# A change to a kernel

A Trainium2 kernel in raw Bass. Each change is traced through the code before it is run; then its result is given, and at the end why.

## The inputs

From the reference program:

~~~python
kernel_name = 'mk_vit_tower_d1_tok_img256_r4_ecae91'
~~~

The reference program's inputs, by name, type and shape:

~~~text
x: float32 [32, 64, 64, 1]
L0_tok_p_w: float32 [3, 32]
L0_tok_p_b: float32 [32]
L0_tok_fw1: float32 [4, 32, 32, 12, 12, 2]
L0_tok_fw2: float32 [4, 32, 32, 12, 12, 2]
L0_tok_w_w: float32 [4, 32, 32]
L0_tok_w_b: float32 [4, 32]
L0_tok_bn_g: float32 [4, 32]
L0_tok_bn_b: float32 [4, 32]
L0_tok_q_w: float32 [32, 1]
L0_tok_q_b: float32 [1]
L0_attn_W_qkv: float32 [192, 64]
L0_attn_b_qkv: float32 [192]
L0_attn_kln_w: float32 [16, 1, 4]
L0_attn_kln_b: float32 [16, 1, 4]
L0_attn_vln_w: float32 [16, 1, 4]
L0_attn_vln_b: float32 [16, 1, 4]
L0_attn_W_proj: float32 [64, 64]
L0_attn_b_proj: float32 [64]
L0_ffn_Wr: float32 [64, 64]
L0_ffn_br: float32 [64]
L0_ffn_W1: float32 [64, 64, 128]
L0_ffn_b1: float32 [64, 128]
L0_ffn_W2: float32 [64, 128, 64]
L0_ffn_b2: float32 [64, 64]
~~~

## The kernel

This version passes the check below. Parts that the changes do not touch are left out, as marked.

~~~python
import concourse.bass as bass
from concourse import mybir
from contextlib import ExitStack
import numpy as np
B, S, CH, LAYERS = 32, 64, 32, 4
QG, JN = 4, 8
KX, KY = 24, 12
KG = KX // QG
GM = KG * KY * 2
NPIX = S * S
CW = 512
NC = NPIX // CW
YF = KY * 2
XB = 4
MK = 6
MSTEPS = KG * KY // MK
EPS = 1e-5
EXPERTS, TOKENS = 64, B * S
SLOT_TILES = 2 * TOKENS // 128 + EXPERTS
PCOLS = 128 + 3
def constants():
    f = np.float64
# ... lines 23 to 53 left out
    grid = np.stack([np.repeat(lin, S), np.tile(lin, S), np.ones(NPIX, np.float32)])
    mask = np.kron(np.eye(16), np.ones((4, 4))) / S
    iota = np.tile(np.arange(64), (128, 1))
    tri = np.triu(np.ones((128, 128)), 1)
    pid = np.arange(128)[:, None]
    out = dict(tri=tri, pid=pid, fy=fy.reshape(128, 48), fx=fx.reshape(128, 48), tx=tx.reshape(96, 256), ty=ty.reshape(96, 256),
               ident=np.eye(128), avg=avg, grid=grid, mask=mask, iota=iota,
               f1=f1.reshape(128, 96), f2=f2.reshape(128, 24), gs=gs.reshape(12, GM))
    return {k: np.ascontiguousarray(v.astype(np.float32)) for k, v in out.items()}
def vit_tower(nc, x, lift_w, fw1, fw2, w_w, scales, q_w, q_b, W_qkv, b_qkv, kln_w, kln_b, vln_w, vln_b,
              W_proj, b_proj, Wr, br, wexp, b2, c_tri, c_pid, c_fy, c_fx, c_tx, c_ty, c_ident, c_avg, c_grid, c_mask, c_iota,
              c_f1, c_f2, c_gs,
              slots_x, slots_y, pixels_out, out):
    fp32 = mybir.dt.float32
    ALU = mybir.AluOpType
    ACT = mybir.ActivationFunctionType
    ctx = ExitStack()
    with ctx:
        def sb(name, shape, dt=fp32):
            return ctx.enter_context(nc.sbuf_tensor(name, shape, dt))
        def sem(name):
            return ctx.enter_context(nc.semaphore(name))
        big = sb("big", [128, JN, NPIX])
        modes = sb("modes", [128, B * GM])
        wmode = sb("wmode", [128, CH, GM])
        work = sb("work", [128, 8832])
        xmode = modes[:, :].rearrange("p (b f) -> p b f", b=B)
        z1t = modes[0:96, 0:2048].rearrange("p (s n) -> p s n", s=4)
        vch = work[:, 0:2048].rearrange("p (s n) -> p s n", s=4)
        vt = work[:, 2048:4096].rearrange("p (s n) -> p s n", s=4)
        cy_ = work[:, 4096:5632]
        dx_ = work[:, 5632:7168]
        xj = work[:, 7168:7744]
        xrow = work[0:4, 0:4608]
        xin = work[:, 4608:5632].rearrange("p (n y) -> p n y", n=B // 2)
        xk = work[0:64, 5632:7168]
        xs_ = work[0:96, 7168:7360].rearrange("p (m f) -> p m f", m=8)
        gsum = work[:, 7360:7504]
        f1, f2 = work[:, 7504:7600], work[0:64, 7600:7648].rearrange("p (a f) -> p a f", a=2)
        gspec = work[0:12, 7648:7792]
        typix = modes[0:103, 2048:4096].rearrange("p (s n) -> p s n", s=2)
        z1mix = modes[0:103, 0:2048].rearrange("p (s n) -> p s n", s=4)
        ymode = work[:, 0:4608].rearrange("p (b f) -> p b f", b=B)
        wring = work[:, 4608:7680].rearrange("p (s m c) -> p s m c", s=2, c=128)
        xring = work[:, 7680:8832].rearrange("p (s m t b) -> p s m t b", s=2, m=MK, t=3)
        z1 = work[:, 4608:6144]
        yq = work[:, 6144:6720]
        stats = work[:, 8064:8448].rearrange("p (n s) -> p n s", s=6)
        yp = work[:, 7488:8064]
        yt = work[0:96, 6720:7488]
        wflat = wmode[:, :, :].rearrange("p o f -> p (o f)")
        flat = big[:, :, :].rearrange("p j n -> p (j n)")
        pos = [0]
        def tail(n, rows=128):
            pos[0] += n
            return flat[0:rows, pos[0] - n:pos[0]]
        TT = 16
# ... lines 111 to 120 left out
        before = tail(17 * 64)
# ... lines 122 to 133 left out
        def tailw(n, rows):
            wpos[0] += n
            return modes[0:rows, wpos[0] - n:wpos[0]]
# ... lines 137 to 159 left out
        banks = [ctx.enter_context(nc.psum_tensor(f"bank{i}", [128, 512], fp32)) for i in range(8)]
        PA, PB, PC, PD = banks[0:2], banks[2:4], banks[4:6], banks[6:8]
        consts_in = sem("consts_in")
        zeroed = sem("zeroed")
        a_full, b_full, c_full, d_full = sem("a_full"), sem("b_full"), sem("c_full"), sem("d_full")
        a_free, b_free, c_free, d_free = sem("a_free"), sem("b_free"), sem("c_free"), sem("d_free")
        first_in, rows_in, pix_in = sem("first_in"), sem("rows_in"), [sem("pix_in0"), sem("pix_in1")]
        xs_ready, lmix_ready = sem("xs_ready"), sem("lmix_ready")
        v_ready, v_copied = sem("v_ready"), sem("v_copied")
        v_free = sem("v_free")
        x_sent = sem("x_sent")
        w_in, w_used = sem("w_in"), sem("w_used")
        cur_ready = sem("cur_ready")
        ring_clear = sem("ring_clear")
        exp_dve, exp_act = sem("exp_dve"), sem("exp_act")
        y_done = sem("y_done")
        yq_in, yp_ready = sem("yq_in"), sem("yp_ready")
        stat_done = sem("stat_done")
        bn_chain, bn_mm, bn_sq, bn_done = sem("bn_chain"), sem("bn_mm"), sem("bn_sq"), sem("bn_done")
        pool_past, dve_past, pe_past = sem("pool_past"), sem("dve_past"), sem("pe_past")
# ... lines 180 to 198 left out
        A0, B0, C0, D0 = 2, 2, 2, 14
        AM, AI, AF = MSTEPS, 32, 64
        BI, BF = 32, 64
        CI, CF = 48, 32
        DI, DF = 48, 16
        AL, BL, CL, DL = AM + AI + AF, BI + BF, CI + CF, DI + DF
        GROUPS = SLOT_TILES // 4
        NFIRST = 16 * (5 + 2 * QG)
        NCONST = 16 * (5 * QG + 6 + 1)
        XJ = 16 * QG * QG
        block = ctx.enter_context(nc.Block())
        @block.sync
        def _(sp):
            sp.dma_start(f1, c_f1).then_inc(first_in, 16)
            for a in range(2):
                sp.dma_start(xin[a * 64:(a + 1) * 64], x.rearrange("(n a) x y o -> a x n (y o)", a=2)[a]).then_inc(first_in, 16)
            sp.dma_start(f2, c_f2.rearrange("(a y) f -> y a f", a=2)).then_inc(first_in, 16)
            sp.dma_start(gspec, c_gs).then_inc(first_in, 16)
            sp.wait_ge(zeroed, 5)
            for g in range(QG):
                r = slice(g * CH, (g + 1) * CH)
                sp.dma_start(liftx[g:g + 1, r], lift_w[0:1, :]).then_inc(first_in, 16)
                sp.dma_start(liftg[g * 3:g * 3 + 3, r], lift_w[1:4, :]).then_inc(first_in, 16)
            def load_weights(l):
                for g in range(QG):
                    fw = (fw1, fw2)[g // 2]
                    k0 = (g % 2) * GM
                    sp.dma_start(wmode[g * CH:(g + 1) * CH, :, :], fw[l, :, :, k0:k0 + GM]).then_inc(w_in, 16)
            def send_spectra(l):
                with sp.Fori(0, JN) as j:
                    sp.wait_ge(d_free, D0 + l * DL + DI + j * 2 + 4)
                    for q in range(QG):
                        for g in range(QG):
                            sp.dma_start(xmode[g * CH:(g + 1) * CH, q * JN + j, :],
                                         xj[q * CH:(q + 1) * CH, g * GM:(g + 1) * GM]).then_inc(x_sent, 16)
            def fetch_mixed(j):
                for q in range(QG):
                    for g in range(QG):
                        sp.dma_start(yq[q * CH:(q + 1) * CH, g * GM:(g + 1) * GM],
                                     ymode[g * CH:(g + 1) * CH, q * JN + j, :]).then_inc(yq_in, 16)
            xv = x.rearrange("(q j) (k r) y o -> j k q (r y o)", q=QG, k=4)
            gv = c_grid.rearrange("p (k n) -> k p n", k=4)
            def pixels(j, k):
                sp.dma_start(typix[96:100, k % 2, :], xv[j, k]).then_inc(pix_in[k % 2], 16)
                sp.dma_start(typix[100:103, k % 2, :], gv[k]).then_inc(pix_in[k % 2], 16)
            load_weights(0)
            for q in range(QG):
                r = slice(q * CH, (q + 1) * CH)
                sp.dma_start(params[r, :, r], w_w.rearrange("l c d -> c l d")).then_inc(consts_in, 16)
# ... lines 248 to 251 left out
                sp.dma_start(qcol[r, q:q + 1], q_w).then_inc(consts_in, 16)
            for dst, src in ((fy, c_fy), (fx, c_fx), (tx, c_tx), (ty, c_ty), (ident, c_ident), (avg, c_avg)):
                sp.dma_start(dst[:, :], src).then_inc(consts_in, 16)
            sp.dma_start(qb[:, :], q_b.rearrange("(a c) -> a c", a=1).broadcast_to([128, 1])).then_inc(consts_in, 16)
            sp.wait_ge(xs_ready, 1)
            for m in range(8):
                g, k0 = m // 2, (m % 2) * 3
                sp.dma_start(xrow[g:g + 1, k0 * B * YF:(k0 + 3) * B * YF], xs_[:, m, :]).then_inc(rows_in, 16)
            sp.wait_ge(a_free, A0 + AM + 2)
            fetch_mixed(0)
            pixels(0, 0)
            pixels(0, 1)
            def first_group(j, last):
                if not last:
                    sp.wait_ge(yp_ready, j + 1)
                    fetch_mixed(j + 1)
                for k in range(2):
                    sp.wait_ge(b_full, B0 + j * 4 + k + 1)
                    pixels(j, k + 2)
                if not last:
                    for k in range(2):
                        sp.wait_ge(b_full, B0 + j * 4 + k + 3)
                        pixels(j + 1, k)
            with sp.Fori(0, JN - 1) as j:
                first_group(j, False)
            first_group(JN - 1, True)
            def rest_of_layer(l):
                sp.wait_ge(a_free, A0 + l * AL + AM + 2)
                fetch_mixed(0)
                with sp.Fori(0, JN - 1) as j:
                    sp.wait_ge(yp_ready, l * JN + j + 1)
                    fetch_mixed(j + 1)
            def next_layer(l):
                sp.wait_ge(w_used, l + 1)
                load_weights(l + 1)
                send_spectra(l)
            next_layer(0)
            with sp.Fori(1, LAYERS - 1) as l:
                rest_of_layer(l)
                next_layer(l)
            rest_of_layer(LAYERS - 1)
            sp.wait_ge(bn_done, LAYERS)
            for dst, src in ((wqkv[0:64, :], W_qkv), (wqkv[64:65, :], b_qkv.rearrange("(a n) -> a n", a=1)),
                             (wproj[0:64, :], W_proj), (wproj[64:65, :], b_proj.rearrange("(a n) -> a n", a=1)),
                             (wroute[0:64, :], Wr), (wroute[64:65, :], br.rearrange("(a n) -> a n", a=1)),
                             (b2all, b2), (mask, c_mask), (iota, c_iota), (tri, c_tri), (pid, c_pid)):
                sp.dma_start(dst, src).then_inc(tail_in, 16)
            for n, src in enumerate((kln_w, vln_w, kln_b, vln_b)):
                sp.dma_start(lnwb[:, n * 64:(n + 1) * 64],
                             src.rearrange("h (a o) d -> a (h o d)", a=1).broadcast_to([128, 64])).then_inc(tail_in, 16)
            sp.wait_ge(b_free, B0 + LAYERS * BL - BF + JN * 2 + 2)
            pv = pixels_out.rearrange("(q j) (h r n) -> r q j h n", q=QG, h=2, r=4)
            for r in range(4):
                sp.dma_start(pv[r], proj[r * 32:r * 32 + QG, :, :, :]).then_inc(pixels_sent, 16)
            sp.wait_ge(pixels_sent, 64)
            for q in range(QG):
                sp.dma_start(res[q * 32:(q + 1) * 32, :].rearrange("p (j n) -> p j n", j=JN),
                             pixels_out[q * JN:(q + 1) * JN].rearrange("j (xp n) -> xp j n", xp=32)).then_inc(res_in, 16)
            sp.wait_ge(texp_ready, 1)
            def weights(i, s):
                es = nc.values_load_multi_w_load_instructions(texp[0:1, bass.ds(i * 16 + s * 4, 4)],
                                                              engines=(mybir.EngineType.SP,), min_val=0,
                                                              max_val=EXPERTS - 1)[1]
                for k in range(4):
                    sp.dma_start(wt[:, s, k, :], wexp[bass.ds(es[k], 1), :, :].rearrange("e p n -> (e p) n")).then_inc(wt_in[s], 16)
            def tokens(i, s):
                rows = slots_x[bass.ds((i * 4 + s) * 512, 512), :].rearrange("(k p) n -> p k n", k=4)
                sp.dma_start(xg[:, s, :].rearrange("p (k n) -> p k n", k=4), rows).then_inc(xg_in[s], 16)
# ... lines 320 to 336 left out
        def _(pool):
            pool.memset(params[:, :, :], 0.0).then_inc(zeroed, 1)
            pool.memset(liftx[:, :], 0.0).then_inc(zeroed, 1)
            pool.memset(liftg[:, :], 0.0).then_inc(zeroed, 1)
            pool.memset(liftt[:, :], 0.0).then_inc(zeroed, 1)
            pool.memset(qcol[:, :], 0.0).then_inc(zeroed, 1)
            nz = SLOT_TILES * 64 // 2
            pool.memset(big[:, 0, 0:nz], 0.0).then_inc(zeroed, 1)
            pool.wait_ge(zeroed, 6)
            for h in range(2):
                pool.dma_start(slots_x[h * SLOT_TILES * 64:(h + 1) * SLOT_TILES * 64, :].rearrange("(p r) n -> p (r n)", p=128),
                               big[:, 0, 0:nz]).then_inc(slots_zeroed, 16)
            def mixing(l):
                pool.wait_ge(x_sent, (l + 1) * JN * XJ)
                pool.sem_inc(pool_past, 1)
                pool.memset(work[:, 4608:7680], 0.0).then_inc(ring_clear, 1)
            def regroup(l):
                with pool.Fori(0, JN) as j:
                    pool.wait_ge(yq_in, (l * JN + j + 1) * XJ)
                    pool.wait_ge(d_full, D0 + l * DL + j * 6 - 4)
                    pool.sem_inc(pool_past, 1)
                    pool.tensor_copy(yp.rearrange("p (y k f) -> p k y f", y=KY // 2, k=KX),
                                     yq.rearrange("p (k y f) -> p k y f", k=KX, y=KY // 2)).then_inc(yp_ready, 1)
            with pool.Fori(0, LAYERS - 1) as l:
                mixing(l)
                regroup(l)
            mixing(LAYERS - 1)
            regroup(LAYERS - 1)
            pool.wait_ge(b_free, B0 + LAYERS * BL - BF + JN * 2 + 2)
            fills = ((xt[64:65, :], 1.0), (rt[64:65, :], 1.0), (ones_m[:, :], 1.0), (xgt[64:128, :, :], 0.0),
                     (xgt[64:65, :, :], 1.0), (run[0][:, 0:64], 0.0), (run[1][:, 0:64], 0.0), (before[:, 0:64], 0.0))
            for n, (dst, value) in enumerate(fills):
                if n:
                    pool.wait_ge(ones_set, n)
                pool.memset(dst, value).then_inc(ones_set, 1)
            pool.wait_ge(slots_zeroed, 32)
            pool.wait_ge(slot_ready, 1)
            for k in range(2):
                for t in range(TT):
                    pool.indirect_dma_start(slots_x, bass.IndirectOffsetOnAxis(ap=slot[:, k * TT + t:k * TT + t + 1], axis=0),
                                            xn[:, t * 64:(t + 1) * 64], None).then_inc(scattered, 16)
            def send(i, s):
                pool.wait_ge(yg_ready, i * 2 + s + 3)
                pool.dma_start(slots_y[bass.ds((i * 2 + s) * 512, 512), :].rearrange("(k p) n -> p k n", k=4),
                               yg[:, s, :].rearrange("p (k n) -> p k n", k=4)).then_inc(yg_out[s], 16)
            with pool.Fori(0, GROUPS // 2) as i:
                send(i, 0)
                send(i, 1)
            for s in range(2):
                pool.wait_ge(yg_out[s], GROUPS // 2 * 16)
            for t in range(TT):
                for k in range(2):
                    pool.indirect_dma_start(ysel[k][:, t * 64:(t + 1) * 64], None, slots_y,
                                            bass.IndirectOffsetOnAxis(ap=slot[:, k * TT + t:k * TT + t + 1],
                                                                      axis=0)).then_inc(gathered[t // 8], 16)
        @block.scalar
        def _(act):
            act.wait_ge(consts_in, NCONST)
            def forward(l):
                def apply(j, c):
                    act.wait_ge(v_free, (l * JN + j) * NC + c + 1)
                    act.wait_ge(v_copied, (l * JN + j) * NC + c + 1)
                    act.activation(vch[:, c % 4, :], big[:, j, c * CW:(c + 1) * CW], ACT.Relu, bias=bn[:, 9:10],
                                   scale=bn[:, 8:9]).then_inc(v_ready, 1)
                def cy_out(j, c):
                    act.wait_ge(b_full, B0 + l * BL + BI + j * NC + c + 1)
                    act.activation(cy_.rearrange("p (f x) -> p f x", f=YF)[:, :, c * 8:(c + 1) * 8],
                                   PB[c % 2][:, 0:192].rearrange("p (x f) -> p f x", x=8), ACT.Copy).then_inc(b_free, 1)
                def x_out(j, h):
                    act.wait_ge(d_full, D0 + l * DL + DI + j * 2 + h + 1)
                    dst = xj.rearrange("p (k y r) -> p y k r", k=KX, y=KY)[:, h * 6:h * 6 + 6]
                    act.activation(dst, PD[h][:, 0:288].rearrange("p (y k r) -> p y k r", y=6, k=KX),
                                   ACT.Copy).then_inc(d_free, 1)
                def group(j, last):
                    for c in range(NC):
                        if c < NC - 3:
                            apply(j, c + 3)
                        elif not last:
                            apply(j + 1, c - (NC - 3))
                        if c == 0:
                            act.wait_ge(c_free, C0 + l * CL + CI + j * 4 + 2)
                        cy_out(j, c)
                    act.wait_ge(x_sent, ((l + 1) * JN + j) * XJ)
                    x_out(j, 0)
                    x_out(j, 1)
                for c in range(3):
                    apply(0, c)
                with act.Fori(0, JN - 1) as j:
                    group(j, False)
                group(JN - 1, True)
            def mixing(l):
                act.wait_ge(x_sent, (l + 1) * JN * XJ)
                def xs(k, h):
                    act.wait_ge(a_full, A0 + l * AL + k * 2 + h - 1)
                    src = xmode[:, :, bass.ds(k * YF + h * 12, 12)].rearrange("p b (m r) -> p m r b", r=2)
                    act.activation(xring[:, h, :, 0, :], src[:, :, 1, :], ACT.Copy, scale=-1.0).then_inc(exp_act, 1)
                    act.activation(xring[:, h, :, 1, :], src[:, :, 0, :], ACT.Copy).then_inc(exp_act, 1)
                    act.activation(xring[:, h, :, 2, :], src[:, :, 1, :], ACT.Copy).then_inc(exp_act, 1)
                def y_out(k, h):
                    act.wait_ge(a_full, A0 + l * AL + k * 2 + h + 1)
                    dst = ymode[:, :, bass.ds(k * YF + h * 12, 12)].rearrange("p b m -> p m b")
                    act.activation(dst, PA[h][:, 0:384].rearrange("p (m b) -> p m b", b=B), ACT.Copy).then_inc(a_free, 1)
                xs(0, 0)
                with act.Fori(0, KG - 1) as k:
                    xs(k, 1)
                    y_out(k, 0)
                    xs(k + 1, 0)
                    y_out(k, 1)
                xs(KG - 1, 1)
                y_out(KG - 1, 0)
                y_out(KG - 1, 1)
            def inverse(l):
                def z1_out(j, p):
                    if p == 0:
                        act.wait_ge(d_full, D0 + l * DL + j * 6)
                    act.wait_ge(c_full, C0 + l * CL + j * 6 + p + 1)
                    dst = z1.rearrange("p (x f) -> p x f", f=YF)[:, :, p * 4:p * 4 + 4]
                    act.activation(dst, PC[p % 2][:, 0:256].rearrange("p (x f) -> p x f", f=4),
                                   ACT.Copy).then_inc(c_free, 1)
                def u_out(j, c):
                    full, free, P, base = ((a_full, a_free, PA, A0 + l * AL + AM), (b_full, b_free, PB, B0 + l * BL))[c % 2]
                    act.wait_ge(full, base + j * 4 + c // 2 + 1)
                    act.activation(big[:, j, c * CW:(c + 1) * CW], P[(c // 2) % 2][:, :], ACT.Identity,
                                   bias=cur[:, 128:129]).then_inc(free, 1)
                for p in range(6):
                    z1_out(0, p)
                def group(j, last):
                    for c in range(NC):
                        u_out(j, c)
                        if c >= 4 and c < 7 and not last:
                            z1_out(j + 1, 2 * (c - 4))
                            z1_out(j + 1, 2 * (c - 4) + 1)
                with act.Fori(0, JN - 1) as j:
                    group(j, False)
                group(JN - 1, True)
            def norm(l):
                act.wait_ge(bn_sq, 2 * l + 1)
                act.activation(bn[:, 5:6], bn[:, 4:5], ACT.Sqrt).then_inc(bn_sq, 1)
# ... lines 475 to 482 left out
            mixing(LAYERS - 1)
            act.wait_ge(cur_ready, LAYERS)
            inverse(LAYERS - 1)
            norm(LAYERS - 1)
            act.wait_ge(ring_clear, LAYERS + 1)
            b0 = B0 + LAYERS * BL - BF
            with act.Fori(0, JN) as j:
                for h in range(2):
                    act.wait_ge(v_free, j * NC + (LAYERS - 1) * JN * NC + h * 4 + 8)
                    act.activation(proj[:, j, h, :], PB[h][:, :], ACT.Identity, bias=qbias[:, 0:1]).then_inc(b_free, 1)
            def deviation(n, scale, bias):
                act.wait_ge(var_ready, n)
                act.activation(red3[:, 0:bias], red2[:, 0:bias], ACT.Sqrt, scale=scale).then_inc(std_ready, 1)
            def xt_out(n):
                for b in range(4):
                    act.wait_ge(xt_full, n * 4 + b + 1)
                    act.activation(xt[0:64, b * 512:(b + 1) * 512], (PB + PC)[b][0:64, :], ACT.Copy).then_inc(xt_ready, 1)
            deviation(1, 1.0, TT)
            xt_out(0)
            for b in range(4):
                act.wait_ge(q_full, b + 1)
                act.activation(qt[:, b * 512:(b + 1) * 512], (PC + PD)[b][0:64, :], ACT.Copy).then_inc(qt_ready, 1)
            deviation(2, 1.0 / 3, 512)
            for b in range(2):
# ... lines 507 to 512 left out
            def turned(i, s):
                act.wait_ge(xg_turned, i * 4 + s + 1)
                act.activation(xgt[0:64, s % 2, :], PA[s % 2][0:64, :], ACT.Copy).then_inc(xgt_ready, 1)
            def units(i, s):
                act.wait_ge(hid_full, i * 4 + s + 1)
                act.activation(hid[:, s % 2, :], PB[s % 2][:, :], ACT.Relu).then_inc(hid_ready, 1)
            def group(i, s, last):
                if s < 2 or not last:
                    act.wait_ge(hid_full, i * 4 + s + 1)
                    turned(i + (s + 2) // 4, (s + 2) % 4)
                if s < 3 or not last:
                    act.wait_ge(yg_full, i * 4 + s + 1)
                    units(i + (s + 1) // 4, (s + 1) % 4)
# ... lines 526 to 534 left out
        def _(dve):
# ... lines 536 to 538 left out
            def forward(l):
                with dve.Fori(0, JN) as j:
                    for c in range(NC):
                        dve.wait_ge(a_full, A0 + l * AL + AM + AI + j * NC + c + 1)
                        dve.wait_ge(b_full, B0 + l * BL + BI + j * NC + c - 3)
                        dve.tensor_copy(vt[:, c % 4, :], PA[c % 2][:, :]).then_inc(a_free, 1)
                        dve.tensor_copy(big[:, j, c * CW:(c + 1) * CW], vch[:, c % 4, :]).then_inc(v_copied, 1)
                    dve.wait_ge(d_full, D0 + l * DL + DI + j * 2)
                    for n in range(4):
                        dve.wait_ge(c_full, C0 + l * CL + CI + j * 4 + n + 1)
                        dve.tensor_copy(dx_[:, n * 384:(n + 1) * 384], PC[n % 2][:, 0:384]).then_inc(c_free, 1)
            def mixing(l):
                dve.wait_ge(ring_clear, l + 1)
                dve.wait_ge(w_in, (l + 1) * 64)
                dve.tensor_copy(cur[:, :], params[:, l, :]).then_inc(cur_ready, 1)
                with dve.Fori(0, KG) as k:
                    for h in range(2):
                        dve.wait_ge(a_full, A0 + l * AL + k * 2 + h - 1)
                        for g in range(QG):
                            r = slice(g * CH, (g + 1) * CH)
                            src = wmode[r, :, bass.ds(k * YF + h * 12, 12)].rearrange("p o m -> p m o")
                            dve.tensor_copy(wring[r, h, :, r], src).then_inc(exp_dve, 1)
                dve.wait_ge(exp_dve, (l + 1) * MSTEPS * QG)
                dve.sem_inc(w_used, 1)
            def first_mix():
                dve.wait_ge(a_full, A0 + AM)
                dve.tensor_copy(z1mix[96:103].rearrange("p s (k n) -> p (s k) n", k=4),
                                lmix[:, :].unsqueeze(1).to_broadcast([7, 16, 128])).then_inc(lmix_ready, 1)
                dve.tensor_copy(typix[0:96].rearrange("p s (k n) -> p (s k) n", k=4),
                                ty[:, :].unsqueeze(1).to_broadcast([96, 8, 256])).then_inc(lmix_ready, 1)
            def inverse(l):
                def yt_out(j, n):
                    if n == 0:
                        dve.wait_ge(c_full, C0 + l * CL + j * 6)
                    dve.wait_ge(d_full, D0 + l * DL + j * 6 + n + 1)
                    dve.tensor_copy(yt[:, n * 384:(n + 1) * 384], PD[n][0:96, 0:384]).then_inc(d_free, 1)
                def z1t_out(j, s):
                    dve.wait_ge(d_full, D0 + l * DL + j * 6 + 2 + s + 1)
                    dve.tensor_copy(z1t[:, s, :], PD[s % 2][0:96, :]).then_inc(d_free, 1)
                def take(j, c):
                    free, base = ((a_free, A0 + l * AL + AM), (b_free, B0 + l * BL))[c % 2]
                    dve.wait_ge(free, base + j * 4 + c // 2 + 3)
                    dve.bn_stats(stats[:, bass.ds(j * NC + c, 1), :],
                                 big[:, j, c * CW:(c + 1) * CW]).then_inc(stat_done, 1)
                yt_out(0, 0)
                yt_out(0, 1)
                def group(j, last):
                    z1t_out(j, 0)
                    z1t_out(j, 1)
                    take(j, 0)
                    z1t_out(j, 2)
                    take(j, 1)
                    z1t_out(j, 3)
                    take(j, 2)
                    if not last:
                        yt_out(j + 1, 0)
                    take(j, 3)
                    if not last:
                        yt_out(j + 1, 1)
                    for c in range(4, NC):
                        take(j, c)
                with dve.Fori(0, JN - 1) as j:
                    group(j, False)
                group(JN - 1, True)
            def norm(l):
                n = [0]
                def step(ins):
                    n[0] += 1
                    ins.then_inc(bn_chain, 1)
                    dve.wait_ge(bn_chain, l * 8 + n[0])
# ... lines 609 to 625 left out
            for n, (P, full, free, k) in enumerate(((PA, a_full, a_free, 0), (PA, a_full, a_free, 1),
                                                    (PB, b_full, b_free, 0), (PB, b_full, b_free, 1))):
                dve.wait_ge(full, k + 1)
                dst = xk.rearrange("p (f n a) -> p f n a", f=2 * KX, n=B // 2)[:, :, n * 4:(n + 1) * 4, :]
                dve.tensor_copy(dst, P[k][0:64, 0:384].rearrange("p (n f a) -> p f n a", n=4, f=2 * KX)).then_inc(free, 1)
            dve.wait_ge(c_full, 1)
            dve.tensor_copy(gsum, PC[0][:, 0:GM]).then_inc(c_free, 1)
            dve.wait_ge(c_full, 2)
            dve.tensor_copy(xs_, PC[1][0:96, 0:192].rearrange("p (m f) -> p m f", m=8)).then_inc(c_free, 1)
            dve.wait_ge(c_free, 4)
            dve.sem_inc(xs_ready, 1)
            for n in range(2 * KG):
                k, b = slice((n // 2) * YF, (n // 2 + 1) * YF), slice((n % 2) * 16, (n % 2 + 1) * 16)
                dve.wait_ge(d_full, n + 1)
                dve.tensor_tensor(xmode[:, b, k], PD[n % 2][:, 0:384].rearrange("p (b f) -> p b f", b=16),
                                  gsum[:, k].unsqueeze(1).to_broadcast([128, 16, YF]), ALU.add).then_inc(d_free, 1)
            dve.wait_ge(d_free, 14)
            dve.sem_inc(x_sent, JN * XJ)
            for n in range(2):
                dve.wait_ge(d_full, 13 + n)
                dve.tensor_copy(lmix[:, n * 64:(n + 1) * 64], PD[n][0:7, 0:64]).then_inc(d_free, 1)
            mixing(0)
            first_mix()
            inverse(0)
            norm(0)
            forward(0)
            with dve.Fori(1, LAYERS - 1) as l:
# ... lines 653 to 664 left out
            def step(ins):
                n[0] += 1
                ins.then_inc(tail_chain, 1)
                dve.wait_ge(tail_chain, n[0])
            def spread(a, k):
                return a.unsqueeze(2).to_broadcast([a.shape[0], a.shape[1], k])
            def grouped(a, k):
                return a.rearrange("p (g k) -> p g k", k=k)
            def normalise(src, dst, groups, k, scale, add, turn):
                width = groups * k
                s, c, w = grouped(src, k), grouped(xc[:, 0:width], k), grouped(sq[:, 0:width], k)
# ... lines 676 to 771 left out
            def outputs(i, s, wait=True):
                dve.wait_ge(yg_full, i * 4 + s + 2)
                if wait:
                    dve.wait_ge(yg_out[s % 2], i * 32 + (s // 2) * 16)
                dve.tensor_copy(yg[:, s % 2, :], PC[s % 2][:, 0:256]).then_inc(yg_ready, 1)
# ... lines 777 to 797 left out
        def _(pe):
# ... lines 799 to 814 left out
            for n in range(2 * KG):
                pe.wait_ge(d_free, n + 1)
                pe.matmul(PD[n % 2][:, 0:384], liftx[:, :], xrow[:, n * 384:(n + 1) * 384], start=True,
                          stop=True).then_inc(d_full, 1)
            pe.wait_ge(consts_in, NCONST)
            for n in range(2):
                pe.wait_ge(d_free, 13 + n)
                pe.matmul(PD[n][0:7, 0:64], liftt[:, :], params[:, 0, n * 64:(n + 1) * 64], start=True,
                          stop=True).then_inc(d_full, 1)
            def forward(l):
                fa, fb, fc, fd = A0 + l * AL + AM + AI, B0 + l * BL + BI, C0 + l * CL + CI, D0 + l * DL + DI
                def turn(j, c):
                    pe.wait_ge(v_ready, (l * JN + j) * NC + c + 1)
                    pe.wait_ge(a_free, fa + j * NC + c + 1)
                    for n in range(4):
                        last = pe.transpose(PA[c % 2][:, n * 128:(n + 1) * 128], vch[:, c % 4, n * 128:(n + 1) * 128],
                                            ident[:, :])
                    last.then_inc(a_full, 1)
                def rows(j, c):
                    pe.wait_ge(a_free, fa + j * NC + c + 3)
                    pe.wait_ge(b_free, fb + j * NC + c + 1)
                    for n in range(4):
                        last = pe.matmul(PB[c % 2][:, n * 48:(n + 1) * 48], vt[:, c % 4, n * 128:(n + 1) * 128], fy[:, :],
                                         start=True, stop=True)
                    last.then_inc(b_full, 1)
                    pe.wait_ge(a_full, fa + j * NC + c + 1)
                    pe.sem_inc(v_free, 1)
                def columns(j):
# ... lines 843 to 849 left out
                    for h in range(2):
                        pe.wait_ge(c_free, fc + j * 4 + 2 * h + 4)
                        pe.wait_ge(d_free, fd + j * 2 + h + 1)
                        for k in range(6):
                            ky = h * 6 + k
                            last = pe.matmul(PD[h][:, k * 48:(k + 1) * 48], dx_[:, ky * 128:(ky + 1) * 128], fx[:, :],
                                             start=True, stop=True)
                        last.then_inc(d_full, 1)
                def group(j, last):
                    for c in range(NC):
                        rows(j, c)
                        if c < NC - 2:
                            turn(j, c + 2)
                        elif not last:
                            turn(j + 1, c - (NC - 2))
                    columns(j)
# ... lines 866 to 868 left out
                    group(j, False)
                group(JN - 1, True)
            def mixing(l):
                with pe.Fori(0, KG) as k:
                    for h in range(2):
                        n = k * 2 + h
                        pe.wait_ge(exp_dve, (l * MSTEPS + n) * QG + QG)
                        pe.wait_ge(exp_act, (l * MSTEPS + n) * 3 + 3)
                        pe.wait_ge(a_free, A0 + l * AL + n + 1)
                        for m in range(MK):
                            o = PA[h][:, m * 64:(m + 1) * 64]
                            pe.matmul(o, wring[:, h, 2 * m, :], xring[:, h, m, 1:3, :].rearrange("p t b -> p (t b)"),
                                      start=True, stop=False)
                            last = pe.matmul(o, wring[:, h, 2 * m + 1, :],
                                             xring[:, h, m, 0:2, :].rearrange("p t b -> p (t b)"), start=False, stop=True)
                        last.then_inc(a_full, 1)
            def inverse(l, first):
                dbase = D0 + l * DL
                def spectra(j, n):
                    if n == 0:
                        pe.wait_ge(yp_ready, l * JN + j + 1)
                    pe.wait_ge(d_free, dbase + j * 6 + n + 1)
                    for k in range(3):
                        last = pe.transpose(PD[n][0:96, k * 128:(k + 1) * 128], yp[:, (n * 3 + k) * 96:(n * 3 + k + 1) * 96], ident[:, :])
                    last.then_inc(d_full, 1)
                def columns(j, p):
                    pe.wait_ge(d_free, dbase + j * 6 + p // 3 + 3)
                    pe.wait_ge(c_free, C0 + l * CL + j * 6 + p + 1)
                    pe.matmul(PC[p % 2][:, 0:256], yt[:, p * 128:(p + 1) * 128], tx[:, :], start=True,
                              stop=True).then_inc(c_full, 1)
                def turn(j, s):
                    pe.wait_ge(c_free, C0 + l * CL + j * 6 + 8)
                    pe.wait_ge(d_free, dbase + j * 6 + 2 + s + 1)
                    for k in range(4):
                        g = s * 4 + k
                        last = pe.transpose(PD[s % 2][0:96, k * 128:(k + 1) * 128], z1[:, g * 96:(g + 1) * 96], ident[:, :])
                    last.then_inc(d_full, 1)
                def rows(j, c):
                    full, free, P, base = ((a_full, a_free, PA, A0 + l * AL + AM), (b_full, b_free, PB, B0 + l * BL))[c % 2]
                    s = c // 2
                    pe.wait_ge(d_free, dbase + j * 6 + 2 + s + 3)
                    pe.wait_ge(free, base + j * 4 + s + 1)
                    o = P[s % 2]
# ... lines 912 to 925 left out
                def group(j, last):
                    turn(j, 0)
                    turn(j, 1)
                    rows(j, 0)
                    turn(j, 2)
                    rows(j, 1)
                    turn(j, 3)
                    rows(j, 2)
                    if not last:
                        spectra(j + 1, 0)
                    rows(j, 3)
                    if not last:
                        spectra(j + 1, 1)
                    for c in range(4, NC):
                        rows(j, c)
                        if c < 7 and not last:
                            columns(j + 1, 2 * (c - 4))
                            columns(j + 1, 2 * (c - 4) + 1)
# ... lines 944 to 955 left out
            def norm(l):
                pe.wait_ge(bn_mm, l * 4 + 1)
                pe.matmul(PD[0][:, 0:1], avg[:, :], bn[:, 0:1], start=True, stop=True).then_inc(bn_mm, 1)
                pe.wait_ge(bn_mm, l * 4 + 3)
                pe.matmul(PD[0][:, 1:2], avg[:, :], bn[:, 3:4], start=True, stop=True).then_inc(bn_mm, 1)
# ... lines 961 to 983 left out
            def tokens_to_columns(src, banks_, full):
                for t in range(TT):
                    last = pe.transpose(banks_[t // 4][0:64, (t % 4) * 128:(t % 4 + 1) * 128], src[:, t * 64:(t + 1) * 64],
                                        ident[:, :])
                    if t % 4 == 3:
                        last.then_inc(full, 1)
# ... lines 990 to 1045 left out
            def turn(i, s):
                pe.wait_ge(xg_in[s], i * 16 + 16)
                pe.sem_inc(pe_past, 1)
                for k in range(4):
                    last = pe.transpose(PA[s % 2][0:64, k * 128:(k + 1) * 128], xg[:, s, k * 64:(k + 1) * 64], ident[:, :])
                last.then_inc(xg_turned, 1)
            def hidden(i, s):
                pe.wait_ge(wt_in[s], i * 64 + 64)
                pe.wait_ge(xgt_ready, i * 4 + s + 1)
                for k in range(4):
                    last = pe.matmul(PB[s % 2][:, k * 128:(k + 1) * 128], wt[:, s, k, 64:192],
                                     xgt[:, s % 2, k * 128:(k + 1) * 128], start=True, stop=True)
                last.then_inc(hid_full, 1)
            def outputs(i, s):
                pe.wait_ge(hid_ready, i * 4 + s + 2)
                pe.wait_ge(yg_ready, i * 4 + s + 1)
                for k in range(4):
                    last = pe.matmul(PC[s % 2][:, k * 64:(k + 1) * 64], hid[:, s % 2, k * 128:(k + 1) * 128],
                                     wt[:, s, k, 0:64], start=True, stop=True)
                last.then_inc(yg_full, 1)
            def group(i, s, last):
                if s < 2 or not last:
                    pe.wait_ge(xgt_ready, i * 4 + s + 1)
                    turn(i + (s + 2) // 4, (s + 2) % 4)
                if s < 3 or not last:
                    pe.wait_ge(hid_ready, i * 4 + s + 1)
                    hidden(i + (s + 1) // 4, (s + 1) % 4)
                outputs(i, s)
# ... lines 1074 to 1090 left out
_INS = ['x', 'L0_tok_p_w', 'L0_tok_p_b', 'L0_tok_fw1', 'L0_tok_fw2', 'L0_tok_w_w', 'L0_tok_w_b', 'L0_tok_bn_g',
# ... lines 1092 to 1094 left out
def kernel(**inputs):
# ... lines 1096 to 1099 left out
    arrays, args = {}, []
    def give(name, a):
        arrays[name] = a
        args.append(nc.dram_tensor(name, a.shape, _mybir.dt.from_np(a.dtype), kind="ExternalInput").ap())
# ... lines 1104 to 1122 left out
            w = np.zeros((EXPERTS, 128, 192), a.dtype)
            w[:, :, 0:64], w[:, 0:64, 64:192] = np.asarray(inputs['L0_ffn_W2']), a
            w[:, 64, 64:192], a = np.asarray(inputs['L0_ffn_b1']), w
        give("in_" + name, a)
    for name, a in constants().items():
        give("const_" + name, a)
    for name in ("slots_x", "slots_y"):
        args.append(nc.dram_tensor(name, (SLOT_TILES * 128, 64), _mybir.dt.float32, kind="Internal").ap())
    args.append(nc.dram_tensor("pixels_out", (B, NPIX), _mybir.dt.float32, kind="Internal").ap())
    args.append(nc.dram_tensor("out_0", (B, S, S), _mybir.dt.float32, kind="ExternalOutput").ap())
    vit_tower(nc, *args)
    r = _run(nc, [arrays], core_ids=[0])
    return r.results[0]["out_0"]
~~~

## The check

Each version is built for the chip and then run in the instruction-level simulator with its race detector on. The run must end, and the outputs must be finite and agree with the reference within bounds. A version can fail by a data race, a semaphore race, a deadlock, NaN or inf, wrong values, a read of memory that it has not written, or a refusal by the build. The simulator fills memory that was never written with NaN and refuses most reads of bytes that still belong to an earlier tile. The race detector takes semaphore waits and drains, with what follows from them, as order. Queue order serves between TensorE's matmuls and transposes, except in the row-tile case below; on another engine it does not order a compute instruction's write after an earlier compute instruction's read, whatever the distance. It also counts as data races, when nothing orders them, two engines on one PSUM bank and 32-partition quadrant, reads included; two matmuls from different row tiles of one tiling mode into one bank and quadrant; and two Pool instructions in which different Q7 cores both read or both write the same 16 partitions, the cores being counted from each operand's start partition. A wait on an engine's compute instruction covers its earlier compute instructions. Most reads of SBUF or PSUM bytes last written under another tensor's name are refused, padding included.

## Change 1, to the kernel above

~~~diff
--- before.py
+++ after.py
@@ -63,7 +63,7 @@
 def vit_tower(nc, x, lift_w, fw1, fw2, w_w, scales, q_w, q_b, W_qkv, b_qkv, kln_w, kln_b, vln_w, vln_b,
               W_proj, b_proj, Wr, br, wexp, b2, c_tri, c_pid, c_fy, c_fx, c_tx, c_ty, c_ident, c_avg, c_grid, c_mask, c_iota,
               c_f1, c_f2, c_gs,
-              slots_x, slots_y, pixels_out, out):
+              slots_x, slots_y, pixels_out, spectra_x, spectra_y, out):
     fp32 = mybir.dt.float32
     ALU = mybir.AluOpType
     ACT = mybir.ActivationFunctionType
@@ -76,14 +76,14 @@
         big = sb("big", [128, JN, NPIX])
         modes = sb("modes", [128, B * GM])
         wmode = sb("wmode", [128, CH, GM])
-        work = sb("work", [128, 8832])
+        work = sb("work", [128, 8896])
         xmode = modes[:, :].rearrange("p (b f) -> p b f", b=B)
         z1t = modes[0:96, 0:2048].rearrange("p (s n) -> p s n", s=4)
         vch = work[:, 0:2048].rearrange("p (s n) -> p s n", s=4)
         vt = work[:, 2048:4096].rearrange("p (s n) -> p s n", s=4)
         cy_ = work[:, 4096:5632]
         dx_ = work[:, 5632:7168]
-        xj = work[:, 7168:7744]
+        xj = work[:, 8320:8896]
         xrow = work[0:4, 0:4608]
         xin = work[:, 4608:5632].rearrange("p (n y) -> p n y", n=B // 2)
         xk = work[0:64, 5632:7168]
@@ -95,7 +95,8 @@
         z1mix = modes[0:103, 0:2048].rearrange("p (s n) -> p s n", s=4)
         ymode = work[:, 0:4608].rearrange("p (b f) -> p b f", b=B)
         wring = work[:, 4608:7680].rearrange("p (s m c) -> p s m c", s=2, c=128)
-        xring = work[:, 7680:8832].rearrange("p (s m t b) -> p s m t b", s=2, m=MK, t=3)
+        xslot = work[:, 7680:8896].rearrange("p (s n) -> p s n", s=2)
+        xring = xslot[:, :, 32:].rearrange("p s (m t b) -> p s m t b", m=MK, t=3)
         z1 = work[:, 4608:6144]
         yq = work[:, 6144:6720]
         stats = work[:, 8064:8448].rearrange("p (n s) -> p n s", s=6)
@@ -167,7 +168,9 @@
         xs_ready, lmix_ready = sem("xs_ready"), sem("lmix_ready")
         v_ready, v_copied = sem("v_ready"), sem("v_copied")
         v_free = sem("v_free")
-        x_sent = sem("x_sent")
+        x_sent, x_in = sem("x_sent"), sem("x_in")
+        y_sent = sem("y_sent")
+        pads_clear = sem("pads_clear")
         w_in, w_used = sem("w_in"), sem("w_used")
         cur_ready = sem("cur_ready")
         ring_clear = sem("ring_clear")
@@ -205,7 +208,7 @@
         GROUPS = SLOT_TILES // 4
         NFIRST = 16 * (5 + 2 * QG)
         NCONST = 16 * (5 * QG + 6 + 1)
-        XJ = 16 * QG * QG
+        XJ = 16 * QG
         block = ctx.enter_context(nc.Block())
         @block.sync
         def _(sp):
@@ -225,17 +228,27 @@
                     k0 = (g % 2) * GM
                     sp.dma_start(wmode[g * CH:(g + 1) * CH, :, :], fw[l, :, :, k0:k0 + GM]).then_inc(w_in, 16)
             def send_spectra(l):
+                def send(j):
+                    sp.wait_ge(d_free, D0 + l * DL + DI + j * 2 + 4)
+                    sp.dma_start(spectra_x[bass.ds(j, 1)].rearrange("a p f -> (a p) f"), xj[:, :]).then_inc(x_sent, 16)
+                def fetch(j):
+                    sp.wait_ge(x_sent, (l * JN + j + 2) * 16)
+                    src = spectra_x[bass.ds(j, 1)].rearrange("a (q c) f -> c (a q) f", q=QG)
+                    for g in range(QG):
+                        sp.dma_start(xmode[g * CH:(g + 1) * CH, :, :].rearrange("p (q j) f -> p j q f", q=QG)[:, j],
+                                     src[:, :, g * GM:(g + 1) * GM]).then_inc(x_in, 16)
                 with sp.Fori(0, JN) as j:
-                    sp.wait_ge(d_free, D0 + l * DL + DI + j * 2 + 4)
-                    for q in range(QG):
-                        for g in range(QG):
-                            sp.dma_start(xmode[g * CH:(g + 1) * CH, q * JN + j, :],
-                                         xj[q * CH:(q + 1) * CH, g * GM:(g + 1) * GM]).then_inc(x_sent, 16)
-            def fetch_mixed(j):
+                    send(j)
+                    fetch(j)
+            def send_mixed(j):
+                sp.dma_start(spectra_y[bass.ds(j, 1)].rearrange("a p q f -> (a p) q f"),
+                             ymode.rearrange("p (q j) f -> p j q f", q=QG)[:, j]).then_inc(y_sent, 16)
+            def fetch_mixed(l, j, sent=JN):
+                sp.wait_ge(y_sent, (l * JN + sent) * 16)
+                src = spectra_y[bass.ds(j, 1)].rearrange("a (g o) q f -> o (a q) g f", g=QG)
                 for q in range(QG):
-                    for g in range(QG):
-                        sp.dma_start(yq[q * CH:(q + 1) * CH, g * GM:(g + 1) * GM],
-                                     ymode[g * CH:(g + 1) * CH, q * JN + j, :]).then_inc(yq_in, 16)
+                    sp.dma_start(yq[q * CH:(q + 1) * CH, :].rearrange("p (g f) -> p g f", g=QG),
+                                 src[:, q, :, :]).then_inc(yq_in, 16)
             xv = x.rearrange("(q j) (k r) y o -> j k q (r y o)", q=QG, k=4)
             gv = c_grid.rearrange("p (k n) -> k p n", k=4)
             def pixels(j, k):
@@ -258,13 +271,16 @@
                 g, k0 = m // 2, (m % 2) * 3
                 sp.dma_start(xrow[g:g + 1, k0 * B * YF:(k0 + 3) * B * YF], xs_[:, m, :]).then_inc(rows_in, 16)
             sp.wait_ge(a_free, A0 + AM + 2)
-            fetch_mixed(0)
+            send_mixed(0)
+            fetch_mixed(0, 0, 1)
             pixels(0, 0)
             pixels(0, 1)
+            with sp.Fori(1, JN) as j:
+                send_mixed(j)
             def first_group(j, last):
                 if not last:
                     sp.wait_ge(yp_ready, j + 1)
-                    fetch_mixed(j + 1)
+                    fetch_mixed(0, j + 1)
                 for k in range(2):
                     sp.wait_ge(b_full, B0 + j * 4 + k + 1)
                     pixels(j, k + 2)
@@ -277,10 +293,13 @@
             first_group(JN - 1, True)
             def rest_of_layer(l):
                 sp.wait_ge(a_free, A0 + l * AL + AM + 2)
-                fetch_mixed(0)
+                send_mixed(0)
+                fetch_mixed(l, 0, 1)
+                with sp.Fori(1, JN) as j:
+                    send_mixed(j)
                 with sp.Fori(0, JN - 1) as j:
                     sp.wait_ge(yp_ready, l * JN + j + 1)
-                    fetch_mixed(j + 1)
+                    fetch_mixed(l, j + 1)
             def next_layer(l):
                 sp.wait_ge(w_used, l + 1)
                 load_weights(l + 1)
@@ -346,22 +365,17 @@
             for h in range(2):
                 pool.dma_start(slots_x[h * SLOT_TILES * 64:(h + 1) * SLOT_TILES * 64, :].rearrange("(p r) n -> p (r n)", p=128),
                                big[:, 0, 0:nz]).then_inc(slots_zeroed, 16)
-            def mixing(l):
-                pool.wait_ge(x_sent, (l + 1) * JN * XJ)
+            def clear_ring(l):
+                pool.sem_inc(pool_past, 1)
+                pool.memset(xslot[:, :, 0:32], 0.0).then_inc(pads_clear, 1)
+                pool.wait_ge(pads_clear, l + 1)
                 pool.sem_inc(pool_past, 1)
                 pool.memset(work[:, 4608:7680], 0.0).then_inc(ring_clear, 1)
-            def regroup(l):
-                with pool.Fori(0, JN) as j:
-                    pool.wait_ge(yq_in, (l * JN + j + 1) * XJ)
-                    pool.wait_ge(d_full, D0 + l * DL + j * 6 - 4)
-                    pool.sem_inc(pool_past, 1)
-                    pool.tensor_copy(yp.rearrange("p (y k f) -> p k y f", y=KY // 2, k=KX),
-                                     yq.rearrange("p (k y f) -> p k y f", k=KX, y=KY // 2)).then_inc(yp_ready, 1)
-            with pool.Fori(0, LAYERS - 1) as l:
-                mixing(l)
-                regroup(l)
-            mixing(LAYERS - 1)
-            regroup(LAYERS - 1)
+            pool.wait_ge(x_in, JN * XJ)
+            clear_ring(0)
+            with pool.Fori(1, LAYERS) as l:
+                pool.wait_ge(d_full, D0 + l * DL)
+                clear_ring(l)
             pool.wait_ge(b_free, B0 + LAYERS * BL - BF + JN * 2 + 2)
             fills = ((xt[64:65, :], 1.0), (rt[64:65, :], 1.0), (ones_m[:, :], 1.0), (xgt[64:128, :, :], 0.0),
                      (xgt[64:65, :, :], 1.0), (run[0][:, 0:64], 0.0), (run[1][:, 0:64], 0.0), (before[:, 0:64], 0.0))
@@ -416,7 +430,7 @@
                         if c == 0:
                             act.wait_ge(c_free, C0 + l * CL + CI + j * 4 + 2)
                         cy_out(j, c)
-                    act.wait_ge(x_sent, ((l + 1) * JN + j) * XJ)
+                    act.wait_ge(x_sent, (l * JN + j + 1) * 16)
                     x_out(j, 0)
                     x_out(j, 1)
                 for c in range(3):
@@ -425,7 +439,7 @@
                     group(j, False)
                 group(JN - 1, True)
             def mixing(l):
-                act.wait_ge(x_sent, (l + 1) * JN * XJ)
+                act.wait_ge(x_in, (l + 1) * JN * XJ)
                 def xs(k, h):
                     act.wait_ge(a_full, A0 + l * AL + k * 2 + h - 1)
                     src = xmode[:, :, bass.ds(k * YF + h * 12, 12)].rearrange("p b (m r) -> p m r b", r=2)
@@ -435,7 +449,7 @@
                 def y_out(k, h):
                     act.wait_ge(a_full, A0 + l * AL + k * 2 + h + 1)
                     dst = ymode[:, :, bass.ds(k * YF + h * 12, 12)].rearrange("p b m -> p m b")
-                    act.activation(dst, PA[h][:, 0:384].rearrange("p (m b) -> p m b", b=B), ACT.Copy).then_inc(a_free, 1)
+                    act.activation(dst, PA[h][:, 32:416].rearrange("p (m b) -> p m b", b=B), ACT.Copy).then_inc(a_free, 1)
                 xs(0, 0)
                 with act.Fori(0, KG - 1) as k:
                     xs(k, 1)
@@ -580,12 +594,21 @@
                     dve.wait_ge(free, base + j * 4 + c // 2 + 3)
                     dve.bn_stats(stats[:, bass.ds(j * NC + c, 1), :],
                                  big[:, j, c * CW:(c + 1) * CW]).then_inc(stat_done, 1)
+                def regroup(j):
+                    dve.wait_ge(yq_in, (l * JN + j + 1) * XJ)
+                    dve.wait_ge(d_full, D0 + l * DL + j * 6 - 4)
+                    dve.sem_inc(dve_past, 1)
+                    dve.tensor_copy(yp.rearrange("p (y k f) -> p k y f", y=KY // 2, k=KX),
+                                    yq.rearrange("p (k y f) -> p k y f", k=KX, y=KY // 2)).then_inc(yp_ready, 1)
+                regroup(0)
                 yt_out(0, 0)
                 yt_out(0, 1)
                 def group(j, last):
                     z1t_out(j, 0)
                     z1t_out(j, 1)
                     take(j, 0)
+                    if not last:
+                        regroup(j + 1)
                     z1t_out(j, 2)
                     take(j, 1)
                     z1t_out(j, 3)
@@ -640,7 +663,8 @@
                 dve.tensor_tensor(xmode[:, b, k], PD[n % 2][:, 0:384].rearrange("p (b f) -> p b f", b=16),
                                   gsum[:, k].unsqueeze(1).to_broadcast([128, 16, YF]), ALU.add).then_inc(d_free, 1)
             dve.wait_ge(d_free, 14)
-            dve.sem_inc(x_sent, JN * XJ)
+            dve.sem_inc(x_sent, 16)
+            dve.sem_inc(x_in, JN * XJ)
             for n in range(2):
                 dve.wait_ge(d_full, 13 + n)
                 dve.tensor_copy(lmix[:, n * 64:(n + 1) * 64], PD[n][0:7, 0:64]).then_inc(d_free, 1)
@@ -875,12 +899,11 @@
                         pe.wait_ge(exp_dve, (l * MSTEPS + n) * QG + QG)
                         pe.wait_ge(exp_act, (l * MSTEPS + n) * 3 + 3)
                         pe.wait_ge(a_free, A0 + l * AL + n + 1)
-                        for m in range(MK):
-                            o = PA[h][:, m * 64:(m + 1) * 64]
-                            pe.matmul(o, wring[:, h, 2 * m, :], xring[:, h, m, 1:3, :].rearrange("p t b -> p (t b)"),
-                                      start=True, stop=False)
-                            last = pe.matmul(o, wring[:, h, 2 * m + 1, :],
-                                             xring[:, h, m, 0:2, :].rearrange("p t b -> p (t b)"), start=False, stop=True)
+                        for m in reversed(range(MK)):
+                            o = PA[h][:, m * 64:m * 64 + 96]
+                            pe.matmul(o, wring[:, h, 2 * m, :], xslot[:, h, m * 96 + 32:m * 96 + 128], start=True, stop=False)
+                            last = pe.matmul(o, wring[:, h, 2 * m + 1, :], xslot[:, h, m * 96:m * 96 + 96], start=False,
+                                             stop=True)
                         last.then_inc(a_full, 1)
             def inverse(l, first):
                 dbase = D0 + l * DL
@@ -1129,6 +1152,8 @@
     for name in ("slots_x", "slots_y"):
         args.append(nc.dram_tensor(name, (SLOT_TILES * 128, 64), _mybir.dt.float32, kind="Internal").ap())
     args.append(nc.dram_tensor("pixels_out", (B, NPIX), _mybir.dt.float32, kind="Internal").ap())
+    args.append(nc.dram_tensor("spectra_x", (JN, QG * CH, QG * GM), _mybir.dt.float32, kind="Internal").ap())
+    args.append(nc.dram_tensor("spectra_y", (JN, QG * CH, QG, GM), _mybir.dt.float32, kind="Internal").ap())
     args.append(nc.dram_tensor("out_0", (B, S, S), _mybir.dt.float32, kind="ExternalOutput").ap())
     vit_tower(nc, *args)
     r = _run(nc, [arrays], core_ids=[0])
~~~

### Trace

1. Hunks in order.
   - The signature gains `spectra_x` and `spectra_y`.
   - `work` grows 8832→8896, and `xj` moves to 8320:8896.
   - `xring` becomes the tail of `xslot` [2 slots × 608], with 32 pad columns per slot.
   - Semaphores `x_in`, `y_sent` and `pads_clear` appear; `XJ` goes 256→64.
   - SP sends spectra through DRAM both ways (`send`, `fetch`, `send_mixed`, `fetch_mixed`).
   - Pool loses `regroup` and gains `clear_ring`.
   - ACT waits move to `x_sent` 16-steps and to `x_in`; `y_out` reads PA 32:416.
   - DVE gains `regroup` inside `inverse`, and the seed increments are split.
   - PE mixing uses 96-column windows, with m reversed.
   - Two Internal DRAM tensors are added.

2. Space. big 131072, modes 18432, wmode 18432 and work 35584 make 203520 B. Inferred from the printed uses:
   - params 2096, cur 524, liftt 28 and lmix 512;
   - fy and fx 384, tx and ty 2048, ident and avg 1024.

   That gives about 210136, plus bn, qcol, biases and other small tensors, against about 212,800. The growth is 256 B and seems to fit, though the exact declarations are left out.

3. Mixing arithmetic. Slot layout: pad 0:32, then per m the triple t0=-im, t1=re, t2=im at 32+96m. Matmul one reads `m*96+32:m*96+128` = t0,t1,t2. Matmul two reads `m*96:m*96+96` = (t2 of m-1, or pad),t0,t1. Window columns 32:64 therefore hold W0·t1+W1·t0 and 64:96 hold W0·t2+W1·t1, the old two sums. Columns 0:32 are junk.

4. Does a window damage a neighbour? m=5 writes 320:416, with 352:416 useful. m=4 writes 256:352 and overwrites only m=5's junk 320:352. The last, m=0, writes 0:96, useful from 32. `PA[h][:, 32:416]` is exactly 6×64 useful columns, and 416 fits the 512-column bank. Each `start=True` clears bank bits, but the earlier pair has already finished accumulating. The Trainium skill's PSUM page says bits are cleared without touching data and that MATMULs complete in program order. In each pair the second matmul finds its whole window's bits set and adds.

5. Are the pads written before PE reads them? Pads are 7680:7712 and 8288:8320. Pool memsets both, waits `pads_clear` l+1, then does the wring memset with `ring_clear`. DVE waits `ring_clear` l+1 before its `exp_dve` increments, and PE waits `exp_dve`. The chain is closed each layer. The other junk, t2 of m-1, was written before `exp_act` reached its count.

6. Is Pool's clear too early now that it waits `d_full >= D0 + l*DL`? DL=64, D0=14 and each forward adds 16 after 48. For l=1 the value 78 is met only by the last `columns(7)` h=1 of forward(0). By then PE has read `dx_` and `cy_`, whose writers it waited for. yq, yt, z1 and yp belong to the finished inverse. Pad 1 lies in `stats` 8064:8448, read by DVE `norm`, which precedes forward (parts of `norm` are left out). Old `xj` 7168:7744 would have collided with the 4608:7680 memset; new `xj` begins at 8320, right after pad 1, and stays clear.

7. The first clear: `pool.wait_ge(x_in, 512)`. DVE raises it after `d_free` 14, so gsum is consumed. gspec (7648:7792, over pad 0) fed the matmul behind DVE's `c_full` wait. xs_ was sent before xrow was used for those matmuls. No reader remains.

8. `xj` cycle. The seed is `x_sent`=16. At l=0, j=0 ACT waits 16; `send(0)` makes 32, `fetch(0)` waits (0+0+2)*16=32, and ACT j=1 waits 32. Middle, l=1, j=3: ACT waits 192 and fetch waits 208. Last j=7 in l=0: fetch waits 144, equal to seed plus 8 sends. ACT's next-layer j=0 wait is also 144. At most one send is in flight, because send j+1 needs `x_out(j+1)`, which waited for send j. No partial DMA counts mix.

9. `x_in`: four fetches × 16 × 8 = 512 per layer, and ACT waits (l+1)*512, full totals only. SP waited `x_sent` before issuing each fetch, so `x_in` full also means the `xj` reads have landed. ACT may then write xring slot 1 (8320:8896) over `xj`. Stats over `xj` come later still, in the inverse.

10. Indices. Fetch maps spectra_x[j][q*32+c, g*144+f] to xmode[g*32+c, q*8+j, f], as before. `send_mixed` stores ymode[p, q*8+j, f]; fetch gives yq[q*32+o, g*144+f] from p=g*32+o, as before. Every SBUF side has partitions only in dim 0 and a contiguous 144-element last dim. The `(a q)` grouping has a of size 1 but, in spectra_y, strides that do not chain; the Trainium skill does not say how the builder treats that.

11. `y_sent`: fetch 0 waits l*128+16 with only one new send issued. Sends 1..7 follow, and each later fetch waits l*128+128. The earlier layer was already waited to its full total. DRAM rows are rewritten next layer only after `yq_in` reached DVE and the chain came round. ymode is overwritten by vch only after `norm`, behind those same `yq_in` waits.

12. Could `regroup` on DVE deadlock? `regroup(0)` needs `yq_in` 64: SP fetch 0 after `a_free` AM+2, from ACT, with no DVE work pending. In group j, `regroup(j+1)` stands after `take(j,0)` and needs fetch j+1, which needs `yp_ready` j+1 from the previous regroup. At l=0, SP may still be in first_group(j-1), waiting `b_full` for rows(j-1,5) and (j-1,7); PE passed those before rows(j,0), which `take(j,0)` required. `spectra(j+1,0)` comes after rows(j,2), and turn(j,2), turn(j,3) do not wait on SP. At the last j no regroup is called. No cycle results.

13. Does regroup overwrite yp under PE? It waits `d_full` base+(j+1)*6-4 = base+6j+2, both transposes of group j. yq is refilled only after `yp_ready`. The count 64 is four DMAs of one j, never two groups. For l=0, j=0 the threshold is 10, harmless. DVE is allowed SBUF to SBUF fp32 copies. yp over xring/wring follows all mixing through `a_free`. The `dve_past` increments match no printed wait.

14. Removed Pool waits: the old `x_sent` total before clearing guarded `xj` in the cleared range, and that overlap is gone. DVE's early wring writes now begin while ACT still drains PD into `xj`, touching disjoint columns. `cur` is rewritten after inverse and norm have used it.

15. Weighing: no fault was found. The riskiest new access is Pool clearing the pads and wring while the last `xj` transfer is still running. It is closed by `xj = work[:, 8320:8896]` together with `pool.wait_ge(d_full, D0 + l * DL)`. Residual doubt lies in the size-1 rearrangement and the space in unprinted lines. The version is expected to pass.

Verdict before the run: it passes the check (chance of passing: 83 in 100).

### Result

The version passed the check.

## Why change 1 passed

A near version failed with a semaphore race:

~~~text
SemaphoreRace: SP (I-6817) waits for semaphore $121 y_sent >= 32, which can be met by SP (I-132) (incremented it to 32) and also by SP (I-132) (incremented it to 128): on hardware the wait may pass after either.
~~~

From that version to this one:

~~~diff
--- before.py
+++ after.py
@@ -238,14 +238,12 @@
                         sp.dma_start(xmode[g * CH:(g + 1) * CH, :, :].rearrange("p (q j) f -> p j q f", q=QG)[:, j],
                                      src[:, :, g * GM:(g + 1) * GM]).then_inc(x_in, 16)
-                send(0)
-                with sp.Fori(1, JN) as j:
+                with sp.Fori(0, JN) as j:
                     send(j)
-                    fetch(j - 1)
-                fetch(JN - 1)
+                    fetch(j)
             def send_mixed(j):
                 sp.dma_start(spectra_y[bass.ds(j, 1)].rearrange("a p q f -> (a p) q f"),
                              ymode.rearrange("p (q j) f -> p j q f", q=QG)[:, j]).then_inc(y_sent, 16)
-            def fetch_mixed(l, j):
-                sp.wait_ge(y_sent, (l * JN + j + 1) * 16)
+            def fetch_mixed(l, j, sent=JN):
+                sp.wait_ge(y_sent, (l * JN + sent) * 16)
                 src = spectra_y[bass.ds(j, 1)].rearrange("a (g o) q f -> o (a q) g f", g=QG)
                 for q in range(QG):
@@ -275,5 +273,5 @@
             sp.wait_ge(a_free, A0 + AM + 2)
             send_mixed(0)
-            fetch_mixed(0, 0)
+            fetch_mixed(0, 0, 1)
             pixels(0, 0)
             pixels(0, 1)
@@ -297,5 +295,5 @@
                 sp.wait_ge(a_free, A0 + l * AL + AM + 2)
                 send_mixed(0)
-                fetch_mixed(l, 0)
+                fetch_mixed(l, 0, 1)
                 with sp.Fori(1, JN) as j:
                     send_mixed(j)
~~~

The easiest place to break was `y_sent`. `with sp.Fori(1, JN) as j: send_mixed(j)` leaves up to seven DMAs in flight on that one semaphore. The Trainium skill's DMA page says a DMA's 16 is the sum of increments from engines that finish independently. With several DMAs in flight together on one semaphore, an intermediate total therefore does not say which one has landed.

The near version waited `(l * JN + j + 1) * 16`. For l=0, j=1 that is 32, while sends 1 to 7 can all be in flight. The message says `y_sent >= 32` can be met when SP (I-132) increments it to 32 and also to 128, so it rejects that wait.

The passing version waits `(l * JN + sent) * 16`. Fetch 0 passes `sent=1` and waits l*128+16 before the other seven sends are issued. Later fetches wait l*128+128, the full total, which only all eight landings can give. The full wait also covers the layer before the next layer's sends.

The same diff moves `fetch(j)` directly behind `send(j)`, so SP waits for each transfer on `x_sent` before it issues the next; ACT's `x_sent` wait before `x_out`, which the diff leaves alone, already kept one transfer in flight. The message does not name `x_sent`; whether the old order failed there was not run alone.

On a chip. No chip run of this version is shown, and a pass in the simulator leaves that open.

The trace in hindsight. The forecast was right. Step 11 decided it: fetch 0 waits l*128+16 with "only one new send issued", and each later fetch waits l*128+128. Step 8 did the same for `x_sent`; its values 32, 192, 208 and 144 recount correctly. One detail is false: step 10 gives every SBUF side a 144-element last dim, but `send` reads `xj[:, :]`, whose contiguous last dim is 576; nothing in the forecast rests on it. Step 15 ranked the Pool clear as riskiest, while the near run broke on `y_sent`, which step 11 had already closed. The pass settles step 10's doubt over the size-1 `(a q)` grouping and step 2's over space, in the build and simulator only. Step 2 rested on left-out declarations, and step 6 partly on the left-out `norm`.

To carry over. When several DMAs in flight increment one semaphore, check for every wait that each increment it does not count is ordered after the wait or after the increments that it counts.
